# A change to a kernel

A Trainium2 kernel in Tile for eight cores. Each change is traced through the code before it is run; then its result is given, and at the end why.

## The inputs

From the reference program:

~~~python
kernel_name = 'mk_adaln_d1_jaxref_r8_e7967e'
~~~

The reference program's inputs, by name, type and shape, before any split over the cores:

~~~text
L0_attn_x: bfloat16 [4, 512, 256]
L0_attn_W_K: bfloat16 [16, 128, 256]
L0_attn_W_Q: bfloat16 [16, 128, 256]
L0_attn_W_V: bfloat16 [16, 128, 256]
L0_attn_W_O: bfloat16 [256, 2048]
L0_ffn_down_w: bfloat16 [256, 128]
L0_ffn_down_b: bfloat16 [128]
L0_ffn_up_w: bfloat16 [128, 256]
L0_ffn_up_b: bfloat16 [256]
L0_ffn_router_w: bfloat16 [256, 8]
L0_ffn_router_b: bfloat16 [8]
L0_ffn_shared_w1: bfloat16 [128, 128]
L0_ffn_shared_b1: bfloat16 [128]
L0_ffn_shared_w2: bfloat16 [128, 128]
L0_ffn_shared_b2: bfloat16 [128]
L0_ffn_core_w: bfloat16 [256, 256]
L0_ffn_core_b: bfloat16 [256]
L0_ffn_e0_w1: bfloat16 [128, 128]
L0_ffn_e0_b1: bfloat16 [128]
L0_ffn_e0_w2: bfloat16 [128, 128]
L0_ffn_e0_b2: bfloat16 [128]
L0_ffn_e1_w1: bfloat16 [128, 256]
L0_ffn_e1_b1: bfloat16 [256]
L0_ffn_e1_w2: bfloat16 [256, 128]
L0_ffn_e1_b2: bfloat16 [128]
L0_ffn_e2_w1: bfloat16 [128, 384]
L0_ffn_e2_b1: bfloat16 [384]
L0_ffn_e2_w2: bfloat16 [384, 128]
L0_ffn_e2_b2: bfloat16 [128]
L0_ffn_e3_w1: bfloat16 [128, 512]
L0_ffn_e3_b1: bfloat16 [512]
L0_ffn_e3_w2: bfloat16 [512, 128]
L0_ffn_e3_b2: bfloat16 [128]
L0_ffn_e4_w1: bfloat16 [128, 128]
L0_ffn_e4_b1: bfloat16 [128]
L0_ffn_e4_w2: bfloat16 [128, 128]
L0_ffn_e4_b2: bfloat16 [128]
L0_ffn_e5_w1: bfloat16 [128, 256]
L0_ffn_e5_b1: bfloat16 [256]
L0_ffn_e5_w2: bfloat16 [256, 128]
L0_ffn_e5_b2: bfloat16 [128]
L0_ffn_e6_w1: bfloat16 [128, 384]
L0_ffn_e6_b1: bfloat16 [384]
L0_ffn_e6_w2: bfloat16 [384, 128]
L0_ffn_e6_b2: bfloat16 [128]
L0_ffn_e7_w1: bfloat16 [128, 512]
L0_ffn_e7_b1: bfloat16 [512]
L0_ffn_e7_w2: bfloat16 [512, 128]
L0_ffn_e7_b2: bfloat16 [128]
L0_c: bfloat16 [4, 256]
L0_wmod: bfloat16 [256, 1536]
~~~

## The kernel

This version passes the check below.

~~~python
import math
from contextlib import ExitStack
import concourse.bass as bass
from concourse import mybir
from concourse.kernels.custom_comms.operand import DstId, remote_transfer
from concourse.libnrt import (
    PhysicalAddress,
    get_dma_mask_from_physical,
    logical_to_physical_core_id,
)
BF = mybir.dt.bfloat16
F32 = mybir.dt.float32
F16 = mybir.dt.float16
ACTF = mybir.ActivationFunctionType
ALU = mybir.AluOpType
POOL = mybir.EngineType.Pool
GUARD_ENGINES = mybir.ALL_ENGINES
LIMIT = 2048
WARM = 10
HID = [128, 256, 384, 512, 128, 256, 384, 512]
COST_LAMBDA = 1e-07
NH = 8
SCALE = 1.0 / math.sqrt(128.0)
LN_EPS = 1e-05
def input_shard_spec():
    ab = ("core_a", "core_b")
    return {
        "L0_attn_x": (ab, None, None),
        "L0_c": (ab, None),
        "L0_attn_W_Q": ("hbm", None, None),
        "L0_attn_W_K": ("hbm", None, None),
        "L0_attn_W_V": ("hbm", None, None),
        "L0_attn_W_O": (None, "hbm"),
    }
def _phys(arm, rank):
    base = arm.logical - arm.logical % 8
    return logical_to_physical_core_id(base + rank, arm.node_id_4, trn_type="TRN2")
def _transfer(arm, dst_rank, src, dst, sem):
    pd = _phys(arm, dst_rank)
    pa = PhysicalAddress.from_phys(pd)
    mask = get_dma_mask_from_physical(arm.pa.phys, pd)
    return bin(mask).count("1"), remote_transfer(
        dst_ids=[DstId(rid=pa.rid, pnc=pa.pnc)],
        dma_engine_mask=mask,
        remote_sem=sem.sem,
        src=src,
        dst=dst,
    )
def kernel(tc, ins, outs):
    nc = tc.nc
    out = outs[0]
    I = {k[3:]: v for k, v in ins.items()}
    with ExitStack() as es:
        sb = es.enter_context(tc.tile_pool(name="sb", bufs=1))
        wk = es.enter_context(tc.tile_pool(name="wk", bufs=2))
        wk4 = es.enter_context(tc.tile_pool(name="wk4", bufs=4))
        wk3 = es.enter_context(tc.tile_pool(name="wk3", bufs=3))
        psc = es.enter_context(tc.tile_pool(name="psc", bufs=4, space=bass.MemoryType.PSUM))
        psz = es.enter_context(tc.tile_pool(name="psz", bufs=2, space=bass.MemoryType.PSUM))
        psg = es.enter_context(tc.tile_pool(name="psg", bufs=2, space=bass.MemoryType.PSUM))
        def sc_tile(dt=F32):
            return psc.tile([128, 512 if dt == F32 else 1024], dt, tag="sc", name="sc")
        def z_tile(dt=F32):
            return psz.tile([128, 512], dt, tag="z", name="z")
        def g_tile(dt=F32):
            return psg.tile([128, 512 if dt == F32 else 1024], dt, tag="g", name="g")
        x_sb = sb.tile([128, 4, 256], BF, name="x_sb")
        E = mybir.EngineType
        xs = I["attn_x"][0].rearrange("(t p) d -> p t d", p=128)
        for t, q in ((0, nc.sync), (2, nc.scalar)):
            q.dma_start(out=x_sb[:, t : t + 2], in_=xs[:, t : t + 2])
        cT = sb.tile([128, 2], BF, name="cT")
        wmod = sb.tile([128, 2, 1536], BF, name="wmod")
        wm = I["wmod"].rearrange("(k p) j -> p k j", p=128)
        with nc.allow_non_contiguous_dma(reason="c as a column"):
            nc.scalar.dma_start(out=wmod[:, :, 0:512], in_=wm[:, :, 0:512])
            nc.gpsimd.dma_start(out=cT[:], in_=I["c"][0].rearrange("(k p) -> p k", p=128))
        wT = {w: sb.tile([128, 2, NH, 128], BF, name=f"wT{w}") for w in "QKV"}
        wOr = sb.tile([128, NH, 256], BF, name="wOr")
        for w in "QK":
            nc.sync.dma_start_transpose(
                out=wT[w][:].rearrange("p c h q -> p c (h q)"), in_=I[f"attn_W_{w}"].rearrange("h p d -> (h p) d")
            )
        nc.sync.dma_start(out=wmod[:, :, 512:1536], in_=wm[:, :, 512:1536])
        nc.sync.dma_start_transpose(out=wOr[:], in_=I["attn_W_O"][:, :])
        nc.sync.dma_start_transpose(
            out=wT["V"][:].rearrange("p c h q -> p c (h q)"), in_=I["attn_W_V"].rearrange("h p d -> (h p) d")
        )
        recv = [sb.tile([128, 256], BF, name=f"recv{p}") for p in range(2)]
        gat = [sb.tile([128, 8, 256], BF, name=f"gat{p}") for p in range(2)]
        ident = sb.tile([128, 128], BF, name="ident")
        identh = sb.tile([128, 128], F16, name="identh")
        mhalf = sb.tile([128, 4], F32, name="mhalf")
        epsc = sb.tile([128, 1], F32, name="epsc")
        wsrc = sb.tile([128, 512], BF, name="wsrc")
        warm = sb.tile([128, 4], F32, name="warm")
        V = sb.tile([128, 4, NH, 132], BF, name="V")
        mv = sb.tile([128, 4, 2], F32, name="mv")
        rstd = sb.tile([128, 4], F32, name="rstd")
        hn = sb.tile([128, 4, 256], F16, name="hn")
        cf = sb.tile([128, 2], F32, name="cf")
        sc_f = sb.tile([128, 2], F32, name="sc_f")
        scb = sb.tile([128, 2], BF, name="scb")
        scbc = sb.tile([128, 2, 128], BF, name="scbc")
        def rstd_of(mv, n, dst):
            nc.vector.tensor_scalar(dst, mv, LN_EPS, None, ALU.add)
            nc.gpsimd.tensor_tensor(dst, dst, mhalf[:, 0:n], ALU.pow)
        brow = sb.tile([128, 128], BF, name="brow")
        onec = sb.tile([128, 1], F32, name="onec")
        NCH = 20
        off = [0, 1, 3, 6, 10, 11, 13, 16]
        sel = sb.tile([128, NCH + 1, 128], BF, name="sel")
        costv = sb.tile([128, 8], F32, name="costv")
        rbf = sb.tile([128, 8], F32, name="rbf")
        dTn = sb.tile([128, 128], BF, name="dTn")
        top2 = [sb.tile([128, 8], F32, name=f"top2_{p}") for p in range(2)]
        gates = [sb.tile([128, 128], F16, name=f"gate{p}") for p in range(2)]
        hT = sb.tile([128, 2, 512], F16, name="hT")
        mcol = sb.tile([128, 8], F32, name="mcol")
        wz = z_tile()
        def filler(n):
            for i in range(n):
                nc.tensor.matmul(
                    wz[:], lhsT=wsrc[:, 0:128], rhs=wsrc[:], start=True, stop=True
                )
        def mod_cols(first, mp):
            for i in range(4):
                for k in range(2):
                    nc.tensor.matmul(
                        mp[:, i : i + 1],
                        lhsT=wmod[:, k, first + i * 128 : first + (i + 1) * 128],
                        rhs=scb[:, k : k + 1],
                        start=(k == 0),
                        stop=(k == 1),
                    )
        def clamp_mm(first, tile=z_tile):
            gp = tile()
            for k in range(2):
                nc.tensor.matmul(
                    gp[:, 0:256], lhsT=scbc[:, k, :], rhs=wmod[:, k, first : first + 256],
                    start=(k == 0), stop=(k == 1),
                )
            return gp
        def clamp_ops(gp, eng, name):
            gs = wk.tile([128, 256], F32, tag="gs", name="gs")
            sgn = wk.tile([128, 256], F32, tag="sgn", name="sgn")
            g = sb.tile([128, 256], F32, name=name)
            nc.scalar.activation(gs[:], gp[:, 0:256], ACTF.Copy, scale=4.0)
            one = [
                lambda: eng.tensor_scalar(sgn[:], gs[:], 0.0, 0.5, ALU.is_ge, ALU.subtract),
                lambda: eng.tensor_tensor(gs[:], sgn[:], gs[:], ALU.mult),
            ]
            if eng is nc.vector:
                return g, one + [
                    lambda: eng.scalar_tensor_tensor(g[:], gs[:], 0.5, sgn[:], ALU.max, ALU.mult)
                ]
            return g, one + [
                lambda: eng.tensor_scalar(gs[:], gs[:], 0.5, None, ALU.max),
                lambda: eng.tensor_tensor(g[:], sgn[:], gs[:], ALU.mult),
            ]
        def mod_evac(dst, mp):
            nc.vector.tensor_copy(mcol[:, dst : dst + 2], mp[:, 0:2])
            nc.vector.tensor_scalar(mcol[:, dst + 2 : dst + 4], mp[:, 2:4], 1.0, None, ALU.add)
        with tc.manual_schedule(engines={E.DVE, E.Pool, E.Activation, E.PE}):
            nc.vector.memset(mhalf[:], -0.5)
            nc.vector.memset(epsc[:], LN_EPS)
            nc.vector.memset(wsrc[:], 0.0)
            nc.vector.memset(brow[:], 0.0)
            nc.gpsimd.memset(ident[:], 1.0)
            nc.gpsimd.affine_select(
                out=ident[:], in_=ident[:], pattern=[[-1, 128]], compare_op=ALU.is_equal,
                fill=0.0, base=0, channel_multiplier=1,
            )
            nc.gpsimd.tensor_copy(identh[:], ident[:])
            nc.gpsimd.memset(V[:, :, :, 128:129], 1.0)
            nc.scalar.preload_act_table_set("natural_log_exp_and_others")
            nc.vector.memset(gat[0][:], 0.0)
            nc.scalar.activation(cf[:], cT[:], ACTF.Exp, scale=-1.0)
            filler(WARM)
            side = [
                lambda: nc.vector.tensor_scalar(cf[:], cf[:], 1.0, None, ALU.add),
                lambda: nc.vector.reciprocal(cf[:], cf[:]),
                lambda: nc.vector.tensor_tensor(sc_f[:], cf[:], cT[:], ALU.mult),
                lambda: nc.vector.tensor_copy(scb[:], sc_f[:]),
            ]
            for t in range(4):
                st = wk.tile([128, 6], F32, tag="st", name="st")
                nc.vector.bn_stats(st[:], x_sb[:, t, :])
                if t > 1:
                    side[t - 2]()
                nc.vector.bn_aggr(mv[:, t, :], st[:])
                if t % 2:
                    two = slice(t - 1, t + 1)
                    nc.scalar.activation(rstd[:, two], mv[:, two, 1], ACTF.Ln, bias=epsc[:])
                    nc.scalar.activation(rstd[:, two], rstd[:, two], ACTF.Exp, scale=-0.5)
            side[2]()
            def scaled(eng, t):
                eng.tensor_scalar(
                    hn[:, t, :], x_sb[:, t, :], mv[:, t, 0:1], rstd[:, t : t + 1], ALU.subtract, ALU.mult
                )
            scaled(nc.gpsimd, 1)
            scaled(nc.vector, 0)
            side[3]()
            nc.scalar.copy(scbc[:], sc_f[:].unsqueeze(2).broadcast_to([128, 2, 128]))
            for t in (2, 3):
                scaled(nc.vector, t)
            mpz = z_tile()
            tph = [g_tile(F16), g_tile(F16)]
            for t in range(4):
                if t == 2:
                    mod_cols(0, mpz)
                for c in range(2):
                    nc.tensor.transpose(
                        tph[c][:, t * 128 : (t + 1) * 128], hn[:, t, c * 128 : (c + 1) * 128], identh[:]
                    )
            mod_evac(0, mpz)
            nc.vector.tensor_scalar(
                hT[:, 0, :], tph[0][:, 0:512], mcol[:, 2:3], mcol[:, 0:1], ALU.mult, ALU.add
            )
            nc.scalar.activation(
                hT[:, 1, :], tph[1][:, 0:512], ACTF.Identity, bias=mcol[:, 1:2], scale=mcol[:, 3:4]
            )
            nc.gpsimd.memset(onec[:], 1.0)
            for e in range(4):
                nc.gpsimd.memset(costv[:, e::4], -COST_LAMBDA * 2.0 * 128 * HID[e])
            for z in (dTn, gates[0], gates[1]):
                nc.gpsimd.memset(z[:], 0.0)
            for z in top2:
                nc.gpsimd.memset(z[:], -3e38)
            nc.gpsimd.memset(sel[:], 1.0)
            nc.gpsimd.affine_select(
                out=sel[:], in_=sel[:], pattern=[[-1, NCH + 1], [0, 128]], compare_op=ALU.is_equal,
                fill=0.0, base=0, channel_multiplier=1,
            )
        down_w = sb.tile([128, 2, 128], BF, name="down_w")
        nc.sync.dma_start(out=down_w[:], in_=I["ffn_down_w"].rearrange("(c p) l -> p c l", p=128))
        rw = sb.tile([128, 2, 8], BF, name="rw")
        nc.sync.dma_start(out=rw[:], in_=I["ffn_router_w"].rearrange("(c p) l -> p c l", p=128))
        rb = sb.tile([128, 8], BF, name="rb")
        nc.sync.dma_start(
            out=rb[:], in_=I["ffn_router_b"].rearrange("(o e) -> o e", o=1).broadcast_to([128, 8])
        )
        b2 = sb.tile([8, 128], BF, name="b2")
        w1 = sb.tile([128, NCH + 1, 128], BF, name="w1")
        w2 = sb.tile([128, NCH + 1, 128], BF, name="w2")
        up_w = sb.tile([128, 256], BF, name="up_w")
        nc.sync.dma_start(out=up_w[:], in_=I["ffn_up_w"][:, :])
        core_w = sb.tile([128, 2, 256], BF, name="core_w")
        nc.sync.dma_start(out=core_w[:], in_=I["ffn_core_w"].rearrange("(c p) l -> p c l", p=128))
        obr = sb.tile([128, 2, 256], BF, name="obr")
        nc.sync.dma_start(out=obr[:, 0, :], in_=I["ffn_up_b"].rearrange("(o p) -> o p", o=1).broadcast_to([128, 256]))
        nc.sync.dma_start(out=obr[:, 1, :], in_=I["ffn_core_b"].rearrange("(o p) -> o p", o=1).broadcast_to([128, 256]))
        nc.sync.dma_start(out=w2[:, NCH, :], in_=I["ffn_shared_w2"][:, :])
        nc.sync.dma_start(out=w1[:, NCH, :], in_=I["ffn_shared_w1"][:, :])
        for e, h in enumerate(HID):
            o, n = off[e], h // 128
            nc.sync.dma_start(
                out=brow[o : o + n, :], in_=I[f"ffn_e{e}_b1"].rearrange("(n p) -> n p", p=128)
            )
            nc.sync.dma_start(
                out=w2[:, o : o + n, :], in_=I[f"ffn_e{e}_w2"].rearrange("(n q) l -> q n l", q=128)
            )
        for i, nm in enumerate(("shared_b1", "down_b", "shared_b2")):
            nc.sync.dma_start(
                out=brow[NCH + i : NCH + i + 1, :], in_=I[f"ffn_{nm}"].rearrange("(o p) -> o p", o=1)
            )
        for e, h in enumerate(HID):
            n = h // 128
            nc.sync.dma_start(out=b2[e : e + 1, :], in_=I[f"ffn_e{e}_b2"].rearrange("(o p) -> o p", o=1))
            nc.sync.dma_start(
                out=w1[:, off[e] : off[e] + n, :], in_=I[f"ffn_e{e}_w1"].rearrange("l (n q) -> l n q", q=128)
            )
        def vcopy(o, i):
            nc.vector.tensor_copy(o, i)
        def acopy(o, i):
            nc.scalar.copy(o, i)
        qkT = sb.tile([128, NH, 2, 512], BF, name="qkT")
        def pair(kind):
            return [sc_tile()[:], sc_tile()[:]] if kind == "sc" else [z_tile()[:], z_tile()[:]]
        def project_qk(h, kind):
            halves = pair(kind)
            for i, w in enumerate("QK"):
                for c in range(2):
                    nc.tensor.matmul(
                        halves[i], lhsT=wT[w][:, c, h, :], rhs=hT[:, c, :], start=(c == 0), stop=(c == 1)
                    )
                (acopy, vcopy)[i](qkT[:, h, i, :], halves[i])
            if 3 <= h < 7:
                o = gat[1][:, 2 * (h - 3) : 2 * (h - 3) + 2, :].rearrange("p a b -> p (a b)")
                nc.scalar.copy(o, wsrc[:])
            between(1)
        def project_v(t, kind):
            halves = pair(kind)
            for hg in range(2):
                for c in range(2):
                    nc.tensor.matmul(
                        halves[hg],
                        lhsT=hT[:, c, t * 128 : (t + 1) * 128],
                        rhs=wT["V"][:, c, hg * 4 : hg * 4 + 4, :],
                        start=(c == 0),
                        stop=(c == 1),
                    )
                (acopy, vcopy)[hg](
                    V[:, t, hg * 4 : hg * 4 + 4, 0:128], halves[hg].rearrange("p (b q) -> p b q", q=128)
                )
            between(1)
        wOT = sb.tile([128, NH, 256], BF, name="wOT")
        def scale_wo(h):
            nc.vector.tensor_tensor(wOT[:, h, :], wOr[:, h, :], ga[:], ALU.mult)
        fill = []
        def between(n):
            for _ in range(min(n, len(fill))):
                fill.pop(0)()
        upg = sb.tile([128, 256], BF, name="upg")
        coreg = sb.tile([128, 2, 256], BF, name="coreg")
        ob = sb.tile([128, 256], F32, name="ob")
        with tc.manual_schedule(engines={E.PE, E.Pool, E.DVE, E.Activation}):
            project_qk(0, "z")
            project_qk(1, "sc")
            project_qk(2, "sc")
            ga, ops = clamp_ops(clamp_mm(512, g_tile), nc.vector, "ga")
            fill += ops
            gb, gops = clamp_ops(clamp_mm(1280, g_tile), nc.gpsimd, "gb")
            for f in gops:
                f()
            project_qk(3, "z")
            fill += [lambda h=h: scale_wo(h) for h in range(NH)]
            project_qk(4, "sc")
            project_qk(5, "sc")
            project_qk(6, "z")
            project_qk(7, "sc")
            project_v(0, "sc")
            project_v(1, "z")
            mpz2 = g_tile()
            mod_cols(768, mpz2)
            mod_evac(4, mpz2)
            project_v(2, "sc")
            project_v(3, "sc")
            between(len(fill))
        cc = es.enter_context(
            tc.collective(
                replica_groups=[list(range(8))],
                shared_outs=[recv[0][:], recv[1][:], gat[0][:], gat[1][:]],
                sems=4,
            )
        )
        R = [sb.tile([128, NH, 2], F32, name=f"R{p}") for p in range(2)]
        zT = [sb.tile([128, NH, 256], BF, name=f"zT{p}") for p in range(2)]
        ptile = {}
        znt = {}
        def scores(p, g):
            if p == 0:
                for h in (2 * g, 2 * g + 1):
                    s = sc_tile()
                    q = qkT[:, h, 0, :]
                    k = qkT[:, h, 1, :]
                    nc.tensor.matmul(s[:, 0:256], lhsT=k[:, 0:128], rhs=q[:, 0:256], start=True, stop=True)
                    nc.tensor.matmul(s[:, 256:384], lhsT=k[:, 128:256], rhs=q[:, 128:256], start=True, stop=True)
                    pT = wk4.tile([128, 3, 128], BF, tag="pT", name="pT")
                    nc.scalar.activation(pT[:].rearrange("p b q -> p (b q)"), s[:, 0:384], ACTF.Exp, scale=SCALE)
                    nc.gpsimd.affine_select(
                        out=pT[:, 0:3:2, :], in_=pT[:, 0:3:2, :], pattern=[[0, 2], [1, 128]],
                        compare_op=ALU.is_ge, fill=0.0, base=0, channel_multiplier=-1,
                    )
                    ptile[0, h] = pT
            else:
                q = qkT[:, g, 0, :]
                k = qkT[:, g, 1, :]
                s = sc_tile()
                s2 = sc_tile()
                nc.tensor.matmul(s[:, 0:256], lhsT=k[:, 256:384], rhs=q[:, 256:512], start=True, stop=True)
                nc.tensor.matmul(s[:, 256:384], lhsT=k[:, 384:512], rhs=q[:, 384:512], start=True, stop=True)
                for j in range(2):
                    nc.tensor.matmul(
                        s2[:, j * 256 : (j + 1) * 256], lhsT=k[:, j * 128 : (j + 1) * 128], rhs=q[:, 256:512],
                        start=True, stop=True,
                    )
                pT = wk3.tile([128, 7, 128], BF, tag="pTb", name="pTb")
                nc.scalar.activation(
                    pT[:, 0:3].rearrange("p b q -> p (b q)"), s[:, 0:384], ACTF.Exp, scale=SCALE
                )
                nc.gpsimd.affine_select(
                    out=pT[:, 0:3:2, :], in_=pT[:, 0:3:2, :], pattern=[[0, 2], [1, 128]],
                    compare_op=ALU.is_ge, fill=0.0, base=0, channel_multiplier=-1,
                )
                nc.scalar.activation(
                    pT[:, 3:7].rearrange("p b q -> p (b q)"), s2[:], ACTF.Exp, scale=SCALE
                )
                ptile[1, g] = pT
        BLK = ((((0, 0),), ((0, 1), (1, 2))), (((0, 3), (1, 5), (2, 0)), ((0, 4), (1, 6), (2, 1), (3, 2))))
        def attend(p, h, later=False, tile=z_tile):
            pT = ptile[p, h]
            z = tile()
            for t, blocks in enumerate(BLK[p]):
                for i, (j, b) in enumerate(blocks):
                    nc.tensor.matmul(
                        z[:, t * 129 : (t + 1) * 129], lhsT=pT[:, b, :], rhs=V[:, j, h, 0:129],
                        start=(i == 0), stop=(i == len(blocks) - 1),
                    )
            zv = z[:, 0:258].rearrange("p (t q) -> p t q", t=2)
            nc.vector.reciprocal(R[p][:, h, :], zv[:, :, 128])
            if h % 2 == 0:
                znt[p, h // 2] = wk3.tile([128, 2, 2, 128], BF, tag="zn", name="zn")
            def norm():
                nc.vector.tensor_tensor(
                    znt[p, h // 2][:, h % 2], zv[:, :, 0:128],
                    R[p][:, h, :].unsqueeze(2).broadcast_to([128, 2, 128]), ALU.mult,
                )
            if later:
                return norm
            norm()
        def transpose_z(p, g, copy, tile=g_tile):
            tp = tile(BF)
            tv = tp[:, 0:512].rearrange("p (i t q) -> p i t q", i=2, t=2)
            for i in range(2):
                for t in range(2):
                    nc.tensor.transpose(tv[:, i, t, :], znt[p, g][:, i, t, :], ident[:])
            copy(zT[p][:, 2 * g : 2 * g + 2, :], tp[:, 0:512].rearrange("p (i q) -> p i q", i=2))
        x1 = [None, None]
        at = [sb.tile([128, 2, 256], BF, name=f"at{p}") for p in range(2)]
        def w_o_part(p, t, ps, heads):
            for h in heads:
                nc.tensor.matmul(
                    ps[:, 0:256], lhsT=zT[p][:, h, t * 128 : (t + 1) * 128], rhs=wOT[:, h, :],
                    start=(h == 0), stop=(h == NH - 1),
                )
        def w_o_copy(p, t, ps):
            (acopy, vcopy)[t](at[p][:, t, :], ps[:, 0:256])
        def exact_attention(p, ps):
            with tc.For_i(0, NH) as h:
                one = bass.ds(h, 1)
                for t in range(2):
                    nk = 2 * p + t + 1
                    s = z_tile()
                    n = nk * 128
                    nc.tensor.matmul(
                        s[:, 0:n], lhsT=qkT[:, one, 0, (nk - 1) * 128 : n].squeeze(1),
                        rhs=qkT[:, one, 1, 0:n].squeeze(1), start=True, stop=True,
                    )
                    sf = wk.tile([128, 512], F32, tag="fs", name="fs")
                    vcopy(sf[:, 0:n], s[:, 0:n])
                    nc.gpsimd.affine_select(
                        out=sf[:, n - 128 : n], in_=sf[:, n - 128 : n], pattern=[[-1, 128]],
                        compare_op=ALU.is_ge, fill=-1e30, base=0, channel_multiplier=1,
                    )
                    m = wk.tile([128, 2], F32, tag="fm", name="fm")
                    nc.vector.reduce_max(m[:, 0:1], sf[:, 0:n], axis=mybir.AxisListType.X)
                    nc.vector.tensor_scalar(sf[:, 0:n], sf[:, 0:n], m[:, 0:1], None, ALU.subtract)
                    nc.scalar.activation(sf[:, 0:n], sf[:, 0:n], ACTF.Exp, scale=SCALE)
                    nc.vector.reduce_sum(m[:, 1:2], sf[:, 0:n], axis=mybir.AxisListType.X)
                    nc.vector.reciprocal(m[:, 1:2], m[:, 1:2])
                    pn = wk.tile([128, 512], BF, tag="fp", name="fp")
                    nc.vector.tensor_scalar(pn[:, 0:n], sf[:, 0:n], m[:, 1:2], None, ALU.mult)
                    tp = psz.tile([128, 1024], BF, tag="z", name="zb")
                    for j in range(nk):
                        nc.tensor.transpose(tp[:, j * 128 : (j + 1) * 128], pn[:, j * 128 : (j + 1) * 128], ident[:])
                    pt = wk.tile([128, 512], BF, tag="ft", name="ft")
                    vcopy(pt[:, 0:n], tp[:, 0:n])
                    z = z_tile()
                    for j in range(nk):
                        nc.tensor.matmul(
                            z[:, 0:128], lhsT=V[:, j, one, 0:128].squeeze(1), rhs=pt[:, j * 128 : (j + 1) * 128],
                            start=(j == 0), stop=(j == nk - 1),
                        )
                    vcopy(zT[p][:, one, t * 128 : (t + 1) * 128].squeeze(1), z[:, 0:128])
            for t in range(2):
                w_o_part(p, t, ps[t], range(NH))
            if p == 1:
                nc.scalar.activation(warm[:], warm[:], ACTF.Gelu)
        okc = [None, None]
        ksum = [None, None]
        def check_1(p):
            a = wk.tile([128, 16], F32, tag="ka", name="ka")
            rv = R[p][:].rearrange("p h t -> p (h t)")
            nc.vector.tensor_scalar(a[:], rv, 2.0**-60, None, ALU.is_ge)
            ksum[p] = wk.tile([128, 1], F32, tag="kb", name="kb")
            nc.vector.scalar_tensor_tensor(a[:], rv, 2.0**60, a[:], ALU.is_le, ALU.mult, accum_out=ksum[p][:])
        def check_2(p):
            ps = z_tile()
            nc.tensor.matmul(ps[0:1, 0:1], lhsT=ksum[p][:], rhs=onec[:], start=True, stop=True)
            okc[p] = sb.tile([1, 1], mybir.dt.int32, name=f"ok{p}")
            vcopy(okc[p][:], ps[0:1, 0:1])
        def guard(p, ps):
            v = nc.values_load(okc[p][0:1, 0:1], engines=GUARD_ENGINES)
            with tc.If(v < LIMIT):
                exact_attention(p, ps)
        xa = [sb.tile([128, 256], F32, name=f"xa{p}") for p in range(2)]
        def send(p, half):
            for arm in tc.SwitchCoreId([POOL], n=256):
                me = arm.logical % 8
                oth = 1 - me % 2
                n, tr = _transfer(arm, me ^ 1, at[p][:, oth, :], recv[p][:], cc.sems[p])
                assert n == 16
                cc.remote_dma_fused([tr])
            nc.vector.tensor_tensor(
                xa[p][:], at[p][:, bass.ds(half, 1), :].squeeze(1),
                x_sb[:, bass.ds(half + 2 * p, 1), :].squeeze(1), ALU.add,
            )
        h2T = [sb.tile([128, 2, 128], F16, name=f"h2T{p}") for p in range(2)]
        def tiny(name, n=8, dt=F32):
            return wk.tile([128, n], dt, tag=name, name=name)
        def receive(p):
            cc.wait_inc(cc.sems[p], 16, acquire=[recv[p][:]])
            xf = sb.tile([128, 256], F32, name=f"x1_{p}")
            nc.vector.tensor_tensor(xf[:], xa[p][:], recv[p][:], ALU.add)
            x1[p] = xf
            st = tiny("st", 6)
            nc.vector.bn_stats(st[:], xf[:])
            mv2 = tiny("mv2", 2)
            nc.vector.bn_aggr(mv2[:], st[:])
            return mv2
        xo = [sb.tile([128, 256], F32, name=f"xo{p}") for p in range(2)]
        def add_bias(p):
            nc.gpsimd.tensor_tensor(xo[p][:], x1[p][:], ob[:], ALU.add)
        def receive_rs(mv2):
            rs = tiny("rs", 1)
            rstd_of(mv2[:, 1:2], 1, rs[:])
            return rs
        def receive_b(p, mv2, rs):
            xf = x1[p]
            h2n = tiny("h2n", 256, F16)
            nc.vector.tensor_scalar(h2n[:], xf[:], mv2[:, 0:1], rs[:], ALU.subtract, ALU.mult)
            return h2n
        def norm_t(p, h2n):
            tps = [sc_tile(F16), sc_tile(F16)] if p else [sc_tile(F16)] * 2
            for c in range(2):
                nc.tensor.transpose(
                    tps[c][:, c * 128 : (c + 1) * 128], h2n[:, c * 128 : (c + 1) * 128], identh[:]
                )
            return tps
        def norm_evac(p, tps, act):
            for c in range(2):
                src = tps[c][:, c * 128 : (c + 1) * 128]
                if c in act:
                    nc.scalar.activation(
                        h2T[p][:, c, :], src, ACTF.Identity, bias=mcol[:, 4 + c : 5 + c], scale=mcol[:, 6 + c : 7 + c]
                    )
                else:
                    nc.vector.tensor_scalar(
                        h2T[p][:, c, :], src, mcol[:, 6 + c : 7 + c], mcol[:, 4 + c : 5 + c], ALU.mult, ALU.add
                    )
        def route_mm(p):
            dn = sc_tile()
            lp = (z_tile, g_tile)[p]()
            for c in range(2):
                nc.tensor.matmul(lp[:, 0:8], lhsT=h2T[p][:, c, :], rhs=rw[:, c, :], start=(c == 0), stop=(c == 1))
                nc.tensor.matmul(dn[:, 0:128], lhsT=down_w[:, c, :], rhs=h2T[p][:, c, :], start=(c == 0), stop=(c == 1))
            return dn, lp
        def route_act(p, dn):
            gh = tiny("gh", 128, BF)
            nc.scalar.activation(gh[:], dn[:, 0:128], ACTF.Gelu, bias=bcol[:, NCH + 1 : NCH + 2])
            return gh
        def route_top(lp):
            lg = tiny("lg")
            nc.vector.tensor_tensor(lg[:], lp[:, 0:8], rbf[:], ALU.add)
            top = tiny("top")
            nc.vector.max(top[:], lg[:])
            dd = tiny("dd")
            nc.vector.tensor_scalar(dd[:], top[:], top[:, 0:1], None, ALU.subtract)
            return lg, top, dd
        def route_th(dd):
            th = tiny("th")
            nc.scalar.activation(th[:], dd[:], ACTF.Tanh, scale=0.5)
            return th
        def route_2(p, th, lg, top, mid=lambda: None):
            t2 = top2[p]
            sg = tiny("sg")
            nc.gpsimd.tensor_scalar(sg[:], lg[:], top[:, 0:1], 2.0, ALU.is_ge, ALU.mult)
            den = tiny("den")
            nc.vector.tensor_scalar(den[:], th[:], -1.0, 1.0, ALU.mult, ALU.add)
            nc.vector.tensor_copy(t2[:, 0:2], top[:, 0:2])
            nc.vector.reciprocal(den[:], den[:])
            mr = tiny("mr")
            nc.vector.match_replace(mr[:], t2[:], lg[:], 3e38)
            ex = tiny("ex")
            ssum = tiny("ssum", 1)
            nc.vector.scalar_tensor_tensor(ex[:], th[:], 1.0, den[:], ALU.add, ALU.mult, accum_out=ssum[:])
            msk = tiny("msk")
            nc.vector.tensor_scalar(msk[:], mr[:], 3e38, 0.5, ALU.is_equal, ALU.mult)
            nc.vector.reciprocal(ssum[:], ssum[:])
            h2n = mid()
            dp = tiny("dp", 1)
            nc.vector.scalar_tensor_tensor(dp[:], ex[:, 1:2], -1.0, ssum[:], ALU.add, ALU.mult)
            return dp, msk, sg, h2n
        def route_tq(dp):
            tq = tiny("tq", 1)
            nc.scalar.activation(tq[:], dp[:], ACTF.Tanh, scale=-0.5)
            return tq
        def route_3(p, tq, msk, sg):
            gt = tiny("gt")
            nc.vector.tensor_scalar(gt[:], sg[:], -1.0, tq[:], ALU.add, ALU.mult)
            nc.vector.scalar_tensor_tensor(gates[p][:, 0:8], gt[:], 1.0, msk[:], ALU.add, ALU.mult)
            g32 = None
            if p == 1:
                g32 = tiny("g32")
                nc.vector.scalar_tensor_tensor(g32[:], gt[:], 1.0, msk[:], ALU.add, ALU.mult)
            return gates[p], g32
        def hid_bias(c0):
            hp_ = sc_tile()
            nc.tensor.matmul(
                hp_[:], lhsT=brow[:], rhs=sel[:, c0 : c0 + 4, :], start=True, stop=False, skip_group_check=True
            )
            return hp_
        def hid_main(c0, hp_, gh):
            first = hp_ is None
            hp_ = sc_tile() if first else hp_
            for j in range(min(4, NCH + 1 - c0)):
                nc.tensor.matmul(
                    hp_[:, j * 128 : (j + 1) * 128], lhsT=w1[:, c0 + j, :], rhs=gh[:],
                    start=first, stop=True, skip_group_check=True,
                )
            return hp_
        def hid_act(c0, hp_, hid):
            nc.scalar.activation(
                hid[:, c0 : c0 + 4, :].rearrange("p a b -> p (a b)"), hp_[:], ACTF.Gelu
            )
        def hid_act_b(c0, hp_, hid):
            for j in range(min(4, NCH + 1 - c0)):
                nc.scalar.activation(
                    hid[:, c0 + j, :], hp_[:, j * 128 : (j + 1) * 128], ACTF.Gelu, bias=bcol[:, c0 + j : c0 + j + 1]
                )
        def y_mm(es, yp, hid):
            for k, e in enumerate(es):
                n = HID[e] // 128
                for j in range(n):
                    nc.tensor.matmul(
                        yp[:, k * 128 : (k + 1) * 128], lhsT=hid[:, off[e] + j, :],
                        rhs=w2[:, off[e] + j, :], start=(j == 0), stop=(j == n - 1),
                    )
            return yp
        def y_gate_act(es, yp, gy, g32):
            for k, e in enumerate(es):
                nc.scalar.activation(
                    gy[:, e, :], yp[:, k * 128 : (k + 1) * 128], ACTF.Copy, scale=g32[:, e : e + 1]
                )
        def y_gate(es, yp, gy, gate):
            n, e = len(es), es[0]
            nc.vector.tensor_tensor(
                gy[:, e : e + n, :], yp[:, 0 : n * 128].rearrange("p (e l) -> p e l", e=n),
                gate[:, e : e + n].unsqueeze(2).broadcast_to([128, n, 128]), ALU.mult,
            )
        def core_mm(gx):
            fo = sc_tile()
            for c in range(2):
                nc.tensor.matmul(fo[:, 0:256], lhsT=gx[:, c, :], rhs=coreg[:, c, :], start=(c == 0), stop=False)
            return fo
        def gate_t(gate):
            tp = g_tile(F16)
            nc.tensor.transpose(tp[:, 0:128], gate[:], identh[:])
            gT = wk.tile([128, 128], F16, tag="gT", name="gT")
            nc.vector.tensor_copy(gT[:], tp[:, 0:128])
            return gT
        def y_sum(tp, gy, gT, hid, es, first, last):
            for e in es:
                if e == 8:
                    nc.tensor.matmul(
                        tp[:, 0:128], lhsT=w2[:, NCH, :], rhs=hid[:, NCH, :], start=(e == first), stop=(e == last)
                    )
                elif e == 9:
                    nc.tensor.matmul(tp[:, 0:128], lhsT=negD[:], rhs=gT[:], start=(e == first), stop=(e == last))
                else:
                    nc.tensor.matmul(tp[:, 0:128], lhsT=gy[:, e, :], rhs=ident[:], start=(e == first), stop=(e == last))
        def y_evac(tp):
            yT = tiny("yT", 128, BF)
            nc.vector.tensor_scalar(yT[:], tp[:, 0:128], ct2[:], None, ALU.add)
            return yT
        def y_up(p, yT, fo):
            nc.tensor.matmul(fo[:, 0:256], lhsT=yT[:], rhs=upg[:], start=False, stop=True)
            res = sb.tile([128, 256], BF, name=f"res{p}")
            nc.vector.tensor_tensor(res[:], fo[:, 0:256], xo[p][:], ALU.add)
            return res
        def gather(p, res, queues):
            for arm in tc.SwitchCoreId([POOL], n=256):
                me = arm.logical % 8
                n, tr = _transfer(arm, 0, res[:], gat[p][:, me, :], cc.sems[2 + p])
                cc.remote_dma_fused([tr])
                if me == 0:
                    tot = sum(
                        bin(get_dma_mask_from_physical(_phys(arm, r), arm.pa.phys)).count("1") for r in range(8)
                    )
                    cc.wait_inc(cc.sems[2 + p], tot, acquire=[gat[p][:]])
            ov = out[:, :, :].rearrange("b (f h p) d -> p b f h d", f=2, h=2)
            for hh in range(2):
                queues[hh].dma_start(
                    out=ov[:, :, p, hh, :], in_=gat[p][:].rearrange("p (b h) d -> p b h d", h=2)[:, :, hh, :]
                )
        bcol = sb.tile([128, 40], F32, name="bcol")
        gb1 = sb.tile([128, NCH], BF, name="gb1")
        csum = sb.tile([128, 8], F32, name="csum")
        ct = sb.tile([128, 1], F32, name="ct")
        ct2 = sb.tile([128, 1], F32, name="ct2")
        negD = sb.tile([128, 128], BF, name="negD")
        def bias_cols():
            bp = g_tile(BF)
            nc.tensor.transpose(bp[:, 0:32], brow[0:32, :], ident[0:32, 0:32])
            nc.tensor.transpose(bp[:, 32:40], b2[:], ident[0:8, 0:8])
            nc.vector.tensor_copy(bcol[:], bp[:, 0:40])
        def const_mm():
            dps = g_tile()
            for e, h in enumerate(HID):
                n = h // 128
                for j in range(n):
                    nc.tensor.matmul(
                        dps[:, e : e + 1], lhsT=w2[:, off[e] + j, :], rhs=gb1[:, off[e] + j : off[e] + j + 1],
                        start=(j == 0), stop=(j == n - 1),
                    )
            dpsum.append(dps)
        dpsum = []
        def const_scale():
            dps = dpsum[0]
            nc.vector.tensor_scalar(dTn[:, 0:8], dps[:, 0:8], -1.0, None, ALU.mult)
            nc.vector.scalar_tensor_tensor(
                csum[:], dps[:, 0:8], 1.0, bcol[:, 32:40], ALU.mult, ALU.add, accum_out=ct[:]
            )
            nc.vector.scalar_tensor_tensor(ct2[:], bcol[:, NCH + 2 : NCH + 3], 0.1, ct[:], ALU.mult, ALU.add)
        def const_finish(copy):
            dp2 = g_tile(BF)
            nc.tensor.transpose(dp2[:, 0:128], dTn[:], ident[:])
            copy(negD[:], dp2[:, 0:128])
        def scale_up():
            nc.gpsimd.tensor_tensor(upg[:], up_w[:], gb[:], ALU.mult)
        def scale_core(c):
            nc.gpsimd.tensor_tensor(coreg[:, c, :], core_w[:, c, :], gb[:], ALU.mult)
        def scale_bias():
            nc.gpsimd.tensor_tensor(ob[:], obr[:, 0, :], obr[:, 1, :], ALU.add)
            nc.gpsimd.tensor_tensor(ob[:], ob[:], gb[:], ALU.mult)
        def scale_shared():
            nc.gpsimd.tensor_scalar(w2[:, NCH, :], w2[:, NCH, :], 0.1, None, ALU.mult)
            nc.gpsimd.tensor_tensor(rbf[:], rb[:], costv[:], ALU.add)
        with tc.manual_schedule(engines={E.PE, E.Activation, E.DVE, E.Pool}):
            half = nc.vector.partition_id() % 2
            scores(0, 0)
            scores(0, 1)
            for g in range(4):
                norms = [attend(0, 2 * g + i, True, (z_tile, sc_tile)[i]) for i in range(2)]
                for f in norms:
                    f()
                if g < 2:
                    scores(0, g + 2)
                else:
                    scores(1, g - 2)
                if g:
                    transpose_z(0, g - 1, acopy)
            attend(1, 0)
            check_1(0)
            scores(1, 2)
            transpose_z(0, 3, vcopy)
            attend(1, 1)
            scores(1, 3)
            check_2(0)
            ps = [g_tile(), g_tile()]
            for t in range(2):
                w_o_part(0, t, ps[t], range(NH))
            guard(0, ps)
            w_o_copy(0, 0, ps[0])
            w_o_copy(0, 1, ps[1])
            send(0, half)
            attend(1, 2)
            scores(1, 4)
            transpose_z(1, 0, vcopy)
            attend(1, 3)
            scores(1, 5)
            scale_up()
            bias_cols()
            attend(1, 4)
            scores(1, 6)
            scale_core(0)
            transpose_z(1, 1, vcopy)
            n0 = receive(0)
            attend(1, 5)
            scores(1, 7)
            nc.scalar.activation(gb1[:], bcol[:, 0:NCH], ACTF.Gelu)
            rs0 = receive_rs(n0)
            scale_bias()
            scale_shared()
            scale_core(1)
            attend(1, 6)
            h2n = receive_b(0, n0, rs0)
            ps = [g_tile(), g_tile()]
            w_o_part(1, 0, ps[0], range(0, 4))
            transpose_z(1, 2, acopy, sc_tile)
            attend(1, 7)
            w_o_part(1, 1, ps[1], range(0, 4))
            check_1(1)
            tp = norm_t(0, h2n)
            norm_evac(0, tp, (0, 1))
            transpose_z(1, 3, vcopy, sc_tile)
            check_2(1)
            for t in range(2):
                w_o_part(1, t, ps[t], range(4, 6))
            for t in range(2):
                w_o_part(1, t, ps[t], range(6, 8))
            guard(1, ps)
            w_o_copy(1, 0, ps[0])
            w_o_copy(1, 1, ps[1])
            send(1, half)
            dn, lp = route_mm(0)
            gh = route_act(0, dn)
            gx = wk.tile([128, 2, 128], BF, tag="gx", name="gx")
            nc.scalar.activation(gx[:], h2T[0][:], ACTF.Gelu)
            lg, top, dd = route_top(lp)
            add_bias(0)
            th = route_th(dd)
            n1 = receive(1)
            rs1 = receive_rs(n1)
            bs = [hid_bias(c0) for c0 in (0, 4, 8)]
            hid = wk.tile([128, NCH + 1, 128], BF, tag="hid", name="hid")
            gy = wk.tile([128, 9, 128], BF, tag="gy", name="gy")
            for c0, b in zip((0, 4, 8), bs):
                hid_main(c0, b, gh)
                hid_act(c0, b, hid)
            dp, msk, sg, h2n = route_2(0, th, lg, top, lambda: receive_b(1, n1, rs1))
            hid_act(12, hid_main(12, hid_bias(12), gh), hid)
            hid_act(16, hid_main(16, hid_bias(16), gh), hid)
            tq = route_tq(dp)
            hid_act_b(20, hid_main(20, None, gh), hid)
            lo, hi = (0, 1, 2, 3), (4, 5, 6, 7)
            ya = y_mm(lo, z_tile(), hid)
            const_mm()
            tps = norm_t(1, h2n)
            norm_evac(1, tps, (0,))
            const_scale()
            yb = y_mm(hi, z_tile(), hid)
            gate, _ = route_3(0, tq, msk, sg)
            dn, lp = route_mm(1)
            gh = route_act(1, dn)
            lg, top, dd = route_top(lp)
            th = route_th(dd)
            add_bias(1)
            y_gate(lo, ya, gy, gate)
            b = hid_bias(0)
            const_finish(nc.vector.tensor_copy)
            gT = gate_t(gate)
            y_gate(hi, yb, gy, gate)
            hid1 = wk.tile([128, NCH + 1, 128], BF, tag="hid", name="hid")
            gy1 = wk.tile([128, 9, 128], BF, tag="gy", name="gy")
            hid_act(0, hid_main(0, b, gh), hid1)
            hid_act(4, hid_main(4, hid_bias(4), gh), hid1)
            hid_act(8, hid_main(8, hid_bias(8), gh), hid1)
            dp, msk, sg, _ = route_2(1, th, lg, top)
            hid_act(12, hid_main(12, hid_bias(12), gh), hid1)
            tq = route_tq(dp)
            hid_act_b(20, hid_main(20, None, gh), hid1)
            hid_act(16, hid_main(16, hid_bias(16), gh), hid1)
            gate, g32 = route_3(1, tq, msk, sg)
            ya = y_mm(lo, z_tile(), hid1)
            y_gate(lo, ya, gy1, gate)
            ytp = g_tile()
            y_sum(ytp, gy, gT, hid, (8, 0, 1, 2, 3, 9), 8, 7)
            y_sum(ytp, gy, gT, hid, hi, 8, 7)
            yT = y_evac(ytp)
            fo = core_mm(gx)
            yb = y_mm(hi[:3], z_tile(), hid1)
            res = y_up(0, yT, fo)
            gather(0, res, (nc.sync, nc.sync))
            gx1 = wk.tile([128, 2, 128], BF, tag="gx", name="gx")
            nc.scalar.activation(gx1[:], h2T[1][:], ACTF.Gelu)
            y_gate_act(hi[:3], yb, gy1, g32)
            yc = y_mm(hi[3:], sc_tile(), hid1)
            gT = gate_t(gate)
            y_gate(hi[3:], yc, gy1, gate)
            ytp = g_tile()
            y_sum(ytp, gy1, gT, hid1, (8, 0, 1, 2, 3), 8, 6)
            fo = core_mm(gx1)
            y_sum(ytp, gy1, gT, hid1, (7, 9, 4, 5, 6), 8, 6)
            yT = y_evac(ytp)
            res = y_up(1, yT, fo)
            gather(1, res, (nc.sync, nc.scalar))
~~~

## The check

Each version is built for the chip and then run in the instruction-level simulator with its race detector on. The run must end, and the outputs must be finite and agree with the reference within bounds. A version can fail by a data race, a semaphore race, a deadlock, NaN or inf, wrong values, a read of memory that it has not written, or a refusal by the build. The simulator fills memory that was never written with NaN and refuses most reads of bytes that still belong to an earlier tile. Tile gives a tile its slot at its first write; tiles of one tag take their slots in the order in which the code first writes them, while other ready work may be reordered; a deadlock over slots is found when the kernel is built. The race detector takes semaphore waits and drains, with what follows from them, as order. Queue order serves between TensorE's matmuls and transposes, except in the row-tile case below; on another engine it does not order a compute instruction's write after an earlier compute instruction's read, whatever the distance. It also counts as data races, when nothing orders them, two engines on one PSUM bank and 32-partition quadrant, reads included; two matmuls from different row tiles of one tiling mode into one bank and quadrant; and two Pool instructions in which different Q7 cores both read or both write the same 16 partitions, the cores being counted from each operand's start partition. A wait on an engine's compute instruction covers its earlier compute instructions. Most reads of SBUF or PSUM bytes last written under another tensor's name are refused, padding included.

## Change 1, to the kernel above

~~~diff
--- before.py
+++ after.py
@@ -15,7 +15,7 @@
 ALU = mybir.AluOpType
 POOL = mybir.EngineType.Pool
 GUARD_ENGINES = mybir.ALL_ENGINES
-LIMIT = 2048
+LIMIT = 4000
 WARM = 10
 HID = [128, 256, 384, 512, 128, 256, 384, 512]
 COST_LAMBDA = 1e-07
~~~

### Trace

1. The diff has one hunk: `LIMIT = 2048` becomes `LIMIT = 4000`. Its only reader is `with tc.If(v < LIMIT):` in `guard`. No tile, bank, semaphore, tag or shape changes. `guard` is called as `guard(0, ps)` and `guard(1, ps)`.

2. What values does `v` take? `check_1` writes `a` as 1.0 or 0.0 for each of the 16 entries of `R[p]` (8 heads by 2 blocks). The second instruction multiplies by `rv <= 2**60` and sums into `ksum[p]`, at most 16 per partition. `check_2` multiplies `ksum[p]`, as lhsT [128,1], by `onec`, all 1.0, so `ps[0,0]` is at most 128 * 16 = 2048. It is copied into int32 `okc[p]`. Before the change, all reciprocals in range gave 2048 < 2048, false. Now 2048 < 4000 is true, and no smaller count makes it false. Both guards therefore enter `exact_attention` on every core, where the earlier version skipped it for healthy data.

3. Does the newly executed body compute the right thing? For p=0, t=0: nk=1, n=128, lhsT is q[0:128], rhs k[0:128]. For p=0, t=1: nk=2, n=256, q[128:256]. For p=1, t=1: nk=4, n=512, q[384:512], one full 2 KiB bank. The mask keeps query minus key >= 0 on the last 128 columns. The row maximum is subtracted, Exp uses SCALE, the masked entries become 0, and the sum is at least 1. The product `V[:, j, one, 0:128]` by `pt` gives [d, query], the layout that `transpose_z` leaves in `zT[p]`. Values agree with the fast path.

4. Is the projection repeated safely? `w_o_part(p, t, ps[t], range(NH))` begins with start at h=0 and stops at h=7, on the separate banks of the two `g_tile()` tiles. The Trainium skill's PSUM page says that the first matmul clears the written-bits of its bank and overwrites, so the old sums in `ps[t]` are replaced, not added to. The groups issued before the guard are closed. This closes.

5. Slots and races inside the loop: each trip first-writes three tiles of tag "z" per t, six in all over two slots, and every one is evacuated by `vcopy` before the slot comes round. Tags fs, fm, fp and ft each have two tiles per trip in two slots. Tile supplies the waits, and the back edge holds barriers. Trip h=0, trip h=3 and trip h=7 differ only in `one`, which stays inside NH = 8. The Pool instruction starts at partition 0 every time, so its cores keep their own partitions. The build already contained this body, so slot planning does not change. No race appears.

6. Who writes each operand in the body before its first read? `qkT` and `V[..., 0:128]` come from the projections, `ident` from Pool, `s`, `sf`, `pn`, `tp` and `pt` are written over exactly the 0:n that is read, both columns of `m` and the slices of `z` and `zT[p]` are written before they are read, and `wOT` comes from `scale_wo`. The line left is `nc.scalar.activation(warm[:], warm[:], ACTF.Gelu)` under `if p == 1`. The tile is declared as `warm = sb.tile([128, 4], F32, name="warm")`. The memsets cover `mhalf`, `epsc`, `wsrc`, `brow`, `ident`, `V`, `gat[0]`, `onec`, `costv`, `dTn`, `gates`, `top2` and `sel`. None names `warm`, no DMA targets it, and no other instruction mentions it.

7. Is that read reached? With p=0 the branch omits it. With p=1, `guard(1, ps)` takes the branch by step 2, runs eight trips and the two projections, then ScalarE reads [128,4] of bytes that nothing has written. In the passing version the line sat in a branch not taken. The read yields the simulator's NaN fill, and Gelu of it goes back into `warm`, which nothing reads later, so outputs would not carry it.

8. Weighing: steps 3 to 5 leave the arithmetic, banks and slots sound, and guard 0 should finish cleanly. The read of `warm` in guard 1 occurs on every schedule and on each core. The check names a read of memory not written as a failure. A report as NaN on the way is the nearest alternative; a pass would require the simulator to overlook a dead value. The forecast is a read of unwritten memory.

Verdict before the run: it reads memory that it has not written, or goes out of bounds (chance of passing: 17 in 100).

### Result

The version read memory that it had not written, or went out of bounds.

~~~text
concourse.bass_interp.WorkerFailure: Worker process crashed during simulation: 5 (exit code 1), 6 (exit code 1), 7 (exit code 1), 8 (exit code 1)
Worker 5 raised RuntimeError: Attempt to read data for sbuf tensor warm_140 (id: 22) accessed memory that's uninitialized
(The other workers' errors are in this exception's `raised`, and on stderr.)
~~~

## Trying a fix

Steps 6 and 7 found this fault: `warm_140` (id 22), which worker 5 reports as uninitialized, is the tile of the `ACTF.Gelu` line under `if p == 1`. It needs one full write before that read; a memset beside the other constants gives it and keeps `LIMIT = 4000`.

~~~diff
--- before.py
+++ after.py
@@ -167,4 +167,5 @@
             nc.vector.memset(wsrc[:], 0.0)
             nc.vector.memset(brow[:], 0.0)
+            nc.vector.memset(warm[:], 0.0)
             nc.gpsimd.memset(ident[:], 1.0)
             nc.gpsimd.affine_select(
~~~

The memset fills all [128, 4] elements of `warm` on every core before either guard, and Tile orders the ScalarE read after it. Gelu of zero is finite. `warm` already has its own place in `sb`, so no space is added. The remaining risk is a race or wrong value behind the first stop: guard 0 ran before it on core 5, but the end of guard 1 and the later sends had not run. That risk looks small. Chance of passing: 88 in 100.

The patched version passed the check.

The run confirms that the ordered memset gives the Gelu its missing write and that the check finds no second fault behind the first; the patched version was not run on a chip. The message names worker 5, and the workers that it lists go up to 8 while `me` runs from 0 to 7, so the try's "on core 5" is not supported: the message shows only that the core of worker 5 had reached the Gelu line. It cures the fault. `LIMIT = 4000` stays and both guards still run, so nothing of the change is given up. The price is one small VectorE memset, executed whether or not the branch is taken. The printed code shows no other operand to mend.

## Why change 1 failed

The deciding rule, that a read of unwritten memory like this ScalarE one is refused, comes from the check and the message. Before the change the untaken branch protected the Gelu line: with healthy data the count equals the old limit, and 2048 < 2048 is false.

On a chip only the checker objects: the ACTIVATE's result goes to `warm`, which nothing else reads, so stale bytes there cannot reach an output. A chip was not run.

The trace in hindsight. The forecast was right, and by the real cause. Steps 2 and 6 decided it, with the part of step 7 that finds the read reached in guard 1.

Step 7 is false in "The read yields the simulator's NaN fill, and Gelu of it goes back into `warm`": the simulator refused the access itself, so no Gelu result was produced.

The result settles step 8's doubt between a NaN report, a pass and a refused read. Worker 5's error is printed; the errors of 6, 7 and 8 are not, and the message lists no other worker, so step 8's "on each core" rests on the code. The patched version passed with both guards still taken, which bears out steps 3 to 5 as far as the check reaches.

To carry over. When a changed threshold makes a formerly untaken branch run, compute the condition's range, then look up a writer for every operand in that branch, including table-warming activations whose result is discarded.
